# Rescheduling the router and expert stages: merged high/low router matmuls, weight splitting moved to GpSimd, combine broadcast placed after the hidden matmuls, and engine order adjusted

A Trainium2 kernel in raw Bass, reviewed for correctness before it was run.

## The reference

~~~python
import numpy as np
import jax
import jax.numpy as jnp
def _softmax(x, axis=-1):
    return jax.nn.softmax(x, axis=axis)
def _gelu(x):
    return jax.nn.gelu(x, approximate=True)
def _silu(x):
    return jax.nn.silu(x)
def _sigmoid(x):
    return jax.nn.sigmoid(x)
def _layernorm(x, axis=-1, eps=1e-05):
    m = jnp.mean(x, axis=axis, keepdims=True)
    v = jnp.var(x, axis=axis, keepdims=True)
    return (x - m) / jnp.sqrt(v + eps)
def _scatter_add(tgt, idx, src, axis=0):
    return tgt.at[idx].add(src)
def _segment_sum(src, seg, n):
    return jax.ops.segment_sum(src, seg, n)
kernel_name = 'mk_xattn_ffn_d1_seqx_r4_182020'
def setup_inputs(seed: int=0):
    np.random.seed(seed)
    _w = jnp.asarray
    def _rec_inputs():
        import jax
        import jax.numpy as jnp
        _rk = jax.random.key(seed)
        x = 0.0003765 + 1 * jax.random.normal(jax.random.fold_in(_rk, 1), (16, 256, 512), jnp.float32)
        _lenS = 256 - jax.random.randint(jax.random.fold_in(_rk, 7), (16,), 0, max(1, 256 // 4) + 1, jnp.int32)
        _lenS2 = 256 - jax.random.randint(jax.random.fold_in(_rk, 8), (16,), 0, max(1, 256 // 4) + 1, jnp.int32)
        _ctx_2048P = jax.random.normal(jax.random.fold_in(_rk, 11), (16, 16, 512), jnp.float32)
        _ctx_2048c = jax.random.dirichlet(jax.random.fold_in(_rk, 511), 0.3 * jnp.ones((16,), jnp.float32), (16, 256))
        _ctx_2048t = jnp.einsum('bsk,bkd->bsd', _ctx_2048c, _ctx_2048P)
        _ctx_2048t = _ctx_2048t * jax.lax.rsqrt(jnp.mean(jnp.square(_ctx_2048t)) + 1e-12) * 0.953939
        ctx_2048 = -0.000292821 + 1.00034 * (_ctx_2048t + 0.3 * jax.random.normal(jax.random.fold_in(_rk, 611), (16, 256, 512), jnp.float32))
        return (x, ctx_2048)
    x, ctx_2048 = _rec_inputs()
    def _L0_xattn_setup():
        import jax, jax.numpy as jnp
        import numpy as np
        key = jax.random.key(seed)
        k1, k2, k3, k4, k5 = jax.random.split(key, 5)
        B, D_MODEL, L = (2, 256, 512)
        HEAD_DIM = 8
        H = D_MODEL // HEAD_DIM
        return {'k': jax.random.normal(k1, (B, D_MODEL, L), dtype=jnp.float32), 'v': jax.random.normal(k2, (B, D_MODEL, L), dtype=jnp.float32), 'q': jax.random.normal(k3, (B, D_MODEL, L), dtype=jnp.float32), 'ssm_kernel': jax.random.normal(k4, (H, L), dtype=jnp.float32), 'D': jax.random.normal(k5, (H,), dtype=jnp.float32), 'head_dim': HEAD_DIM}
    _L0_xattn_all = _L0_xattn_setup()
    _L0_xattn_in = {k: v for k, v in _L0_xattn_all.items() if k in ('ssm_kernel', 'D')}
    del _L0_xattn_all
    def _L0_ffn_setup():
        import jax, jax.numpy as jnp
        import numpy as np
        IN_F, OUT_F = (512, 512)
        N_EXPERTS, RANK, TOP_K = (8, 128, 2)
        key = jax.random.key(seed)
        k_x, k_r, k_a, k_b = jax.random.split(key, 4)
        hidden_states = jax.random.normal(k_x, (4, 1024, IN_F), dtype=jnp.float32)
        router_w = jax.random.normal(k_r, (IN_F, N_EXPERTS), dtype=jnp.float32) * IN_F ** (-0.5)
        Wa = jax.random.normal(k_a, (N_EXPERTS, IN_F, RANK), dtype=jnp.float32) * IN_F ** (-0.5)
        Wb = jax.random.normal(k_b, (N_EXPERTS, RANK, OUT_F), dtype=jnp.float32) * RANK ** (-0.5)
        return {'hidden_states': hidden_states, 'router_w': router_w, 'Wa': Wa, 'Wb': Wb}
    _L0_ffn_all = _L0_ffn_setup()
    _L0_ffn_in = {k: v for k, v in _L0_ffn_all.items() if k in ('router_w', 'Wa', 'Wb')}
    del _L0_ffn_all
    return {'x': x, 'ctx_2048': ctx_2048, 'L0_xattn_ssm_kernel': _L0_xattn_in['ssm_kernel'], 'L0_xattn_D': _L0_xattn_in['D'], 'L0_ffn_router_w': _L0_ffn_in['router_w'], 'L0_ffn_Wa': _L0_ffn_in['Wa'], 'L0_ffn_Wb': _L0_ffn_in['Wb']}
def reference(x, ctx_2048, L0_xattn_ssm_kernel, L0_xattn_D, L0_ffn_router_w, L0_ffn_Wa, L0_ffn_Wb):
    import jax
    import jax.numpy as jnp
    def _L0_xattn_ref(k, v, q, ssm_kernel, D, head_dim):
        import jax, jax.numpy as jnp
        import numpy as np
        B, HD, L = k.shape
        H = HD // head_dim
        fft_size = 2 * L
        k_ = k.reshape(B, H, head_dim, L)
        v_ = v.reshape(B, H, head_dim, L)
        q_ = q.reshape(B, H, head_dim, L)
        kv = jnp.einsum('bhil,bhjl->bijhl', k_, v_)
        kv_f = jnp.fft.rfft(kv, n=fft_size)
        kernel_f = jnp.fft.rfft(ssm_kernel, n=fft_size)
        y = jnp.fft.irfft(kv_f * kernel_f, n=fft_size)[..., :L]
        out = y + kv * D[None, None, None, :, None]
        out = jnp.einsum('bijhl,bhil->bjhl', out, q_)
        out = jnp.transpose(out, (0, 2, 1, 3)).reshape(B, H * head_dim, L)
        return out.astype(k.dtype)
    def _L0_ffn_ref(hidden_states, router_w, Wa, Wb):
        import jax, jax.numpy as jnp
        import numpy as np
        IN_F, OUT_F = (512, 512)
        N_EXPERTS, RANK, TOP_K = (8, 128, 2)
        B, S, D = hidden_states.shape
        x = hidden_states.reshape(-1, D)
        norm = jnp.maximum(jnp.linalg.norm(x, axis=-1, keepdims=True), 1e-12)
        router_logits = x / norm @ router_w
        routing_weights = jax.nn.softmax(router_logits.astype(jnp.float32), axis=-1)
        rw, selected_experts = jax.lax.top_k(routing_weights, TOP_K)
        rw = rw / jnp.sum(rw, axis=-1, keepdims=True)
        rw = rw.astype(hidden_states.dtype)
        combine = jnp.sum(jax.nn.one_hot(selected_experts, N_EXPERTS, dtype=rw.dtype) * rw[..., None], axis=1)
        out = jnp.zeros((x.shape[0], OUT_F), dtype=hidden_states.dtype)
        for e in range(N_EXPERTS):
            out = out + combine[:, e, None] * (x @ Wa[e] @ Wb[e])
        return out.reshape(B, S, OUT_F)
    x = x + _L0_xattn_ref(ctx_2048, ctx_2048, _layernorm(x, axis=-1), L0_xattn_ssm_kernel, L0_xattn_D, 8)
    x = x + _L0_ffn_ref(_layernorm(x, axis=-1), L0_ffn_router_w, L0_ffn_Wa, L0_ffn_Wb)
    return x
_drawn_inputs = setup_inputs
def setup_inputs(seed=0):
    import zlib
    import numpy as np
    out = dict(_drawn_inputs(seed))
    spreads = {}
    factors = {'L0_ffn_router_w': 5.157, 'L0_ffn_Wa': 4.433, 'L0_ffn_Wb': 4.433}
    for name, (base, spread) in spreads.items():
        noise = np.random.default_rng([zlib.crc32(name.encode()), seed]).standard_normal(out[name].shape)
        drawn = base * np.exp(spread * noise) if base else spread * noise
        out[name] = jnp.asarray(drawn.astype(out[name].dtype))
    for name, factor in factors.items():
        out[name] = (out[name] * factor).astype(out[name].dtype)
    return out
~~~

## The kernel before

This version passed the check below.

Parts that the change does not touch are left out, as marked.

~~~python
from contextlib import ExitStack
import concourse.bass as bass
from concourse import mybir
F32 = mybir.dt.float32
F32R = mybir.dt.float32r
ALU = mybir.AluOpType
ACT = mybir.ActivationFunctionType
AX_X = mybir.AxisListType.X
P = 128
B = 16
HD = 8
H = 32
L = 512
NB = L // P
HALF = 2
BH = B // HALF
CH = HD * BH
REC = 36 * BH
D4 = 3 * CH
D0 = D4 + CH // 2
QREC = REC + 3 * BH
CREC = CH + 3 * BH
NREC = NB * HALF
G = 4
NG = H // G
HEADS = 2
E = 8
RANK = 128
EPS = 1e-5
HUGE = 3.0e38
PAD = P + L
PARTS = [(0, 0), (0, 1), (1, 0)]
TH = HEADS * P
USES = E + HEADS
FRONT = [[], [], [("T", 0)], [("T", 1)], [("L", 0)], [], [("R", 0)], []]
BACK = [[("S", 0), ("S", 1)], [("S", 2), ("S", 3)], [("S", 4), ("S", 5)], [("S", 6), ("S", 7)],
# ... lines 37 to 39 left out
def loads(g, s, ring):
    return g * (G // ring) + s // ring + 1
def before(g, s, n):
    return isinstance(g, int) and head(g, s) < n
def exists(g, s):
    return not isinstance(g, int) or 0 <= head(g, s) < H
def half_no(g, j):
    return HEADS * g + j
def half_exists(g, j):
    return not isinstance(g, int) or 0 <= half_no(g, j) < H // HEADS
def half_before(g, j, n):
    return isinstance(g, int) and half_no(g, j) < n
def tile(j, i):
    return (HEADS * j + i) % G
def expert_steps(g, s, r):
    j, p = s // HEADS, s % HEADS * NB + r
    back = [(what, j - 2, n) for what, n in BACK[p]] if half_exists(g, j - 2) else []
    front = [(what, j - 1, n) for what, n in FRONT[p]] if half_exists(g, j - 1) else []
    return back + front
SUMS = 9
ROUTE = 17
def build(nc, x_t, c_t, taps, skip, w_r, w_a, w_b, consts, select, out_t):
    padded = [nc.dram_tensor(f"padded_taps_{part}", [H, PAD], F32, kind="Internal").ap() for part in ("high", "low")]
    with ExitStack() as ctx:
        def sb(name, shape, dt=F32):
            return ctx.enter_context(nc.sbuf_tensor(name, shape, dt))
        def parts(name, shape):
            high = sb(name + "_high", shape, F32R)
            place = nc.sbuf_base
            low = sb(name + "_low", shape, F32R)
            return (high, low), nc.alloc_sbuf_tensor_at(name, shape, F32, offset=place)
        def sem(name):
            return ctx.enter_context(nc.semaphore(name))
        def bank(name):
            return ctx.enter_context(nc.psum_tensor(name, [P, 512], F32))
        cst = sb("cst", [P, P + E])
        ident, preference = cst[:, 0:P], cst[:, P:P + E]
        ones_f, ones = sb("ones_f", [40, E]), sb("ones", [40, E], F32R)
        minus_half = sb("minus_half", [P, G])
        wa, wa_f = parts("wa", [P, NB, E, RANK])
        wb, wb_f = parts("wb", [P, E, L])
        wr, wr_f = parts("wr", [P, NB, E])
        skips = sb("skips", [H, 1])
        x_in = sb("x_in", [P, G, L])
        c_in = sb("c_in", [P, 2, NREC, CREC])
        toep = [sb(f"toep{k}", [P, 2, L], F32R) for k in range(2)]
        csum4 = sb("csum4", [P, NREC, CH // 2])
        csum2 = sb("csum2", [P, NREC, CH // 4])
        half = sb("half", [P, NREC, BH])
        csum1 = sb("csum1", [P, NREC, BH])
        csum = sb("csum", [P, NREC, BH])
# ... lines 91 to 138 left out
        s_x2, s_mo2, s_dev2, s_ve2 = sem("x2_ready"), sem("mean_steps2"), sem("deviations2"), sem("var_eps2")
        s_rs2, s_nn0, s_nn, s_rl = sem("rstd2_ready"), sem("length_part"), sem("squared_length"), sem("rlength_ready")
        s_res, s_xn, s_xT, s_xev = sem("residual_kept"), sem("xn_ready"), sem("xn_transposed"), sem("xn_high")
        s_xlo = sem("xn_low")
        s_lg, s_rt, s_ex = sem("logits"), sem("routing_steps"), sem("exp_done")
        s_cT, s_cH, s_cL = sem("combine_transposed"), sem("combine_high"), sem("combine_low")
        s_cc, s_hh, s_hl = sem("combine_copied"), sem("hidden_high"), sem("hidden_low")
        s_e, s_eu = sem("expert_done"), sem("expert_used")
        s_out = [sem(f"stored{i}") for i in range(G)]
        weights = [[k[:] for k in (*wr, wr_f)]] + [[k[:, c] for k in (*wa, wa_f)] for c in range(NB)]
        weights += [[k[:, n:n + E // 2] for k in (*wb, wb_f)] for n in (0, E // 2)]
        WEIGHTS = [(0, 1), (2, 3), (4,), (5, 6)]
        block = ctx.enter_context(nc.Block())
        def run(eng, group):
            group(0)
            group(1)
            with eng.Fori(2, NG - 1) as g:
                group(g)
            group(NG - 1)
            group(NG)
        @block.sync
        def _(sp):
# ... lines 161 to 170 left out
            def load_toeplitz(g, s):
                if not before(g, s, 2):
                    sp.wait_ge(s_y, NB * (head(g, s) - 1))
                for k in range(2):
                    sp.dma_start(toep[k][:, s % 2, :].bitcast(F32), bass.AP(padded[k].tensor, head(g, s) * PAD + 1, [[1, P], [1, L]]))\
# ... lines 176 to 184 left out
            for k in range(2):
                sp.dma_start(padded[k], kpp[k].bitcast(F32)).then_inc(s_padw, 16)
            sp.dma_start(ones_f[:], select).then_inc(s_ones, 16)
            sp.dma_start(wr_f[:], w_r.rearrange("(c p) e -> p c e", p=P)).then_inc(s_load[0], 16)
            sp.wait_ge(s_padw, 32)
            load_toeplitz(0, 0)
            for c in range(NB):
                sp.dma_start(wa_f[:, c], w_a[:, c * P:(c + 1) * P, :].rearrange("e p n -> p e n"))\
                    .then_inc(s_load[1 + c], 16)
            for n in range(2):
                part = slice(n * E // 2, (n + 1) * E // 2)
# ... lines 196 to 219 left out
        def _(pool):
            def power(out, base, done):
                nc.gpsimd.tensor_tensor(out, base, minus_half[:, 0:1], ALU.pow).then_inc(done, 1)
            def shift(out, nmean, rstd, done):
                nc.gpsimd.tensor_tensor(out, nmean, rstd, ALU.mult).then_inc(done, 1)
            def prep(g, s):
                h, k = head(g, s), s % 2
                pool.wait_ge(s_c[k], 16 * loads(g, s, 2))
                if not before(g, s, 1):
                    pool.wait_ge(s_cd, h)
                c = c_in[:, k]
                nc.gpsimd.tensor_tensor(csum4[:], c[:, :, 0:32], c[:, :, 32:64], ALU.add).then_inc(s_cs, 1)
                pool.wait_ge(s_cs, 3 * h + 1)
                nc.gpsimd.tensor_tensor(csum2[:], csum4[:, :, 0:16], csum4[:, :, 16:32], ALU.add).then_inc(s_cs, 1)
                pool.wait_ge(s_cs, 3 * h + 2)
                nc.gpsimd.tensor_tensor(csum1[:], csum2[:, :, 0:8], csum2[:, :, 8:16], ALU.add).then_inc(s_cs, 1)
                pool.wait_ge(s_cs, 3 * h + 3)
                nc.gpsimd.tensor_tensor(csum[:], csum1[:], half[:], ALU.mult).then_inc(s_csum, 1)
                pool.wait_ge(s_csum, h + 1)
                if not before(g, s, 2):
                    pool.wait_ge(s_y, NB * (h - 1))
                elif s == 1:
                    pool.wait_ge(s_padw, 32)
                nc.gpsimd.tensor_tensor(
                    prod[:, k, :, D0:REC].rearrange("p n (k b) -> p n k b", b=BH),
                    c[:, :, 0:CH].rearrange("p n (k b) -> p n k b", b=BH),
                    csum[:].unsqueeze(2).to_broadcast([P, NREC, HD, BH]), ALU.subtract).then_inc(s_cd, 1)
                pool.wait_ge(s_ve1, h + 1)
                power(rstd1[:, k:k + 1], ve1[:, k:k + 1], s_rstd1)
                pool.wait_ge(s_rstd1, h + 1)
                shift(shift1[:, k:k + 1], nmean1[:, k:k + 1], rstd1[:, k:k + 1], s_sh1)
            def q_sums(g, s):
                pool.wait_ge(s_qev, 2 * head(g, s) + 2)
                q = qs[:, s % 2]
                for d in (1, 2, 3):
                    nc.gpsimd.tensor_tensor(q[:, :, (d - 1) * CH:d * CH], q[:, :, D0:D0 + CH],
                                            q[:, :, D0 + d * BH:D0 + d * BH + CH], ALU.add).then_inc(s_qs, 1)
                nc.gpsimd.tensor_tensor(q[:, :, D4:D0], q[:, :, D0:D0 + 32], q[:, :, D0 + 32:D0 + 64], ALU.add)\
                    .then_inc(s_qs, 1)
            def lengths(g, s):
                h, i = head(g, s), s % G
                pool.wait_ge(s_ve2, h + 1)
                power(rstd2[:, i:i + 1], ve2[:, i:i + 1], s_rs2)
                pool.wait_ge(s_rs2, h + 1)
                shift(shift2[:, i:i + 1], nmean2[:, i:i + 1], rstd2[:, i:i + 1], s_sh2)
                pool.wait_ge(s_nn, h + 1)
                j = s // HEADS
                if not half_before(g, j, 2):
                    pool.wait_ge(s_rt, ROUTE * (half_no(g, j) - 2) + 1)
                power(rlen[:, i:i + 1], nn2[:, i:i + 1], s_rl)
            def part_sums(g, s):
                h = head(g, s)
                pool.wait_ge(s_wt, NB * (h + 1))
                if not before(g, s, 1):
                    pool.wait_ge(s_att, h)
                nc.gpsimd.tensor_tensor(att[:], w[:, :, CH:2 * CH], w[:, :, 2 * CH:D4], ALU.add).then_inc(s_d23, 1)
            nc.gpsimd.memset(minus_half[:], -0.5).then_inc(s_half, 1)
            nc.gpsimd.memset(half[:], 0.5).then_inc(s_half, 1)
            nc.gpsimd.memset(comb_t[:].bitcast(F32), 0.0).then_inc(s_zero, 1)
            pool.wait_ge(s_half, 2)
            prep(0, 0)
            q_sums(0, 0)
            def group(g):
                for s in range(G):
                    if exists(g, s + 1):
                        prep(g, s + 1)
                    if exists(g, s - 1):
                        lengths(g, s - 1)
                    if exists(g, s + 1):
                        q_sums(g, s + 1)
                    if exists(g, s):
                        part_sums(g, s)
            run(pool, group)
        @block.scalar
        def _(act):
            def q_out(g, s):
                h = head(g, s)
                act.wait_ge(s_qT, h + 1)
                if not before(g, s, 2):
                    act.wait_ge(s_wt, NB * (h - 1))
                src = t_ps[:].rearrange("p (n c) -> p n c", n=NREC)
                nc.scalar.copy(qs[:, s % 2, :, D0:D0 + CH], src).then_inc(s_qev, 1)
                nc.scalar.copy(qs[:, s % 2, :, REC:QREC], src[:, :, 0:3 * BH]).then_inc(s_qev, 1)
            def moments(row, h, k, total, nmean, dev, steps, done):
                nc.scalar.activation(junk[:], row, ACT.Copy, accum_out=total[:, k:k + 1]).then_inc(steps, 1)
                act.wait_ge(steps, 2 * h + 1)
                nc.scalar.mul(nmean[:, k:k + 1], total[:, k:k + 1], -1.0 / L).then_inc(steps, 1)
                act.wait_ge(steps, 2 * h + 2)
                nc.scalar.activation(junk[:], row, ACT.Square, bias=nmean[:, k:k + 1], accum_out=dev[:, k:k + 1])\
                    .then_inc(done, 1)
            def moments1(g, s):
                h, k = head(g, s), s % 2
                act.wait_ge(s_x[s % G], 16 * loads(g, s, G))
                if not before(g, s, 2):
                    act.wait_ge(s_qn, h - 1)
                if not before(g, s, 3):
                    act.wait_ge(s_dev2, h - 2)
                elif h:
                    act.wait_ge(s_dev1, h)
                moments(x_in[:, s % G, :], h, k, total1, nmean1, dev1, s_mo1, s_dev1)
            def moments2(g, s):
                h, i = head(g, s), s % G
                act.wait_ge(s_x2, h + 1)
                act.wait_ge(s_dev1, min(h + 3, H) if isinstance(g, int) else h + 3)
                moments(x_in[:, i, :], h, i, total2, nmean2, dev2, s_mo2, s_dev2)
            def split_pairs(g, s):
                h, k = head(g, s), s % 2
                act.wait_ge(s_prod, h + 1)
                nc.scalar.copy(pair[0][:, k], prod[:, k]).then_inc(s_ph, 1)
            def norm(out, row, rstd, shift, done):
                nc.scalar.activation(out, row, ACT.Identity, bias=shift, scale=rstd).then_inc(done, 1)
            def norm_q(g, s):
                h, k = head(g, s), s % 2
                act.wait_ge(s_sh1, h + 1)
                if not before(g, s, 1):
                    act.wait_ge(s_qT, h)
                norm(qn[:], x_in[:, s % G, :], rstd1[:, k:k + 1], shift1[:, k:k + 1], s_qn)
            def norm_x(g, j, i):
                k, n = tile(j, i), half_no(g, j) * HEADS + i
                act.wait_ge(s_sh2, n + 1)
                if not (half_before(g, j, 1) and i == 0):
                    act.wait_ge(s_xT, n)
                norm(xn[:], x_in[:, k, :], rstd2[:, k:k + 1], shift2[:, k:k + 1], s_xn)
            def keep(g, j, i):
                k, n = tile(j, i), head(g, HEADS * j + i)
                act.wait_ge(s_x2, n + 1)
                if not half_before(g, j, 2):
                    act.wait_ge(s_out[k], 16 * (g + j // 2))
                nc.scalar.copy(res[:, k, :], x_in[:, k, :]).then_inc(s_res, 1)
            def xn_out(g, j, i):
                act.wait_ge(s_xT, half_no(g, j) * HEADS + i + 1)
                if not half_before(g, j, 2):
                    act.wait_ge(s_e, USES * (half_no(g, j) - 2) + E)
                nc.scalar.copy(xn_t[0][:, j % 2, :, i * P:(i + 1) * P], m_ps[:].rearrange("p (c t) -> p c t", c=NB))\
                    .then_inc(s_xev, 1)
            def exponentials(g, j):
                act.wait_ge(s_rt, ROUTE * half_no(g, j) + 3)
                nc.scalar.activation(ex[:], lg[:, 1], ACT.Exp).then_inc(s_ex, 1)
            def combine_high(g, j):
                act.wait_ge(s_cT, half_no(g, j) + 1)
                if half_before(g, j, 1):
                    act.wait_ge(s_zero, 1)
                else:
                    act.wait_ge(s_e, USES * (half_no(g, j) - 1) + E)
                nc.scalar.copy(comb_t[0:E, :], m_ps[0:E, 0:TH]).then_inc(s_cH, 1)
            def copy_weights(g, j, e):
                u = half_no(g, j)
                act.wait_ge(s_e, USES * u + e + 1)
                if e >= 2:
                    act.wait_ge(s_eu, USES * u + e - 1)
                nc.scalar.copy(cw[:, e % 2, :], e_ps[e % 2][:, TH:2 * TH]).then_inc(s_cc, 1)
            def hidden_high(g, j, e):
                act.wait_ge(s_eu, USES * half_no(g, j) + e + 2)
                nc.scalar.copy(hs[0][:, e:e + 2, :], hw[:, e:e + 2, :]).then_inc(s_hh, 1)
            def front(step, g, s, *n):
                if half_exists(g, s // HEADS - 1):
                    step(g, s // HEADS - 1, *n)
            def back(step, g, s, *n):
                if half_exists(g, s // HEADS - 2):
                    step(g, s // HEADS - 2, *n)
            def even_head(g, s):
                if exists(g, s + 1):
                    moments1(g, s + 1)
                back(copy_weights, g, s, 0)
                back(copy_weights, g, s, 1)
                front(keep, g, s, 0)
                if exists(g, s + 1):
                    norm_q(g, s + 1)
                if exists(g, s - 1):
                    moments2(g, s - 1)
                back(hidden_high, g, s, 0)
                back(copy_weights, g, s, 2)
                back(copy_weights, g, s, 3)
                front(norm_x, g, s, 0)
                if exists(g, s + 1):
                    q_out(g, s + 1)
                back(hidden_high, g, s, 2)
                back(copy_weights, g, s, 4)
                if exists(g, s + 1):
                    split_pairs(g, s + 1)
                back(copy_weights, g, s, 5)
                front(xn_out, g, s, 0)
                front(norm_x, g, s, 1)
                back(hidden_high, g, s, 4)
                back(copy_weights, g, s, 6)
                back(copy_weights, g, s, 7)
                front(xn_out, g, s, 1)
            def odd_head(g, s):
                back(hidden_high, g, s, 6)
                if exists(g, s + 1):
                    moments1(g, s + 1)
                    norm_q(g, s + 1)
                if exists(g, s - 1):
                    moments2(g, s - 1)
                front(keep, g, s, 1)
                front(exponentials, g, s)
                if exists(g, s + 1):
                    split_pairs(g, s + 1)
                    q_out(g, s + 1)
                front(combine_high, g, s)
            def group(g):
                for s in range(G):
                    (odd_head if s % HEADS else even_head)(g, s)
                    if before(g, s, 1):
                        act.wait_ge(s_ones, 16)
                        nc.scalar.copy(ones[:], ones_f[:]).then_inc(s_sel, 1)
                    for k in WEIGHTS[s] if before(g, s, G) else ():
                        act.wait_ge(s_load[k], 16)
                        nc.scalar.copy(weights[k][0], weights[k][2]).then_inc(s_high, 1)
            moments1(0, 0)
            norm_q(0, 0)
            split_pairs(0, 0)
            q_out(0, 0)
            run(act, group)
        @block.tensor
        def _(pe):
            def transpose_blocks(out, block_of, done):
                for n in range(NB):
                    turned = pe.matmul(out[:, n * P:(n + 1) * P], block_of(n), ident, start=(n == 0),
                                       stop=(n == NB - 1), is_transpose=True, skip_group_check=True)
                turned.then_inc(done, 1)
            def turn_q(g, s):
                h = head(g, s)
                pe.wait_ge(s_qn, h + 1)
                if not before(g, s, 2):
                    pe.wait_ge(s_x2, h - 1)
                transpose_blocks(t_ps, lambda n: qn[:, n * P:(n + 1) * P], s_qT)
            def convolve(g, s, r):
                h = head(g, s)
                if r == 0:
                    pe.wait_ge(s_t[s % 2], 32 * loads(g, s, 2))
                    pe.wait_ge(s_pair, h + 1)
                if not (before(g, s, 1) and r < 2):
                    pe.wait_ge(s_wt, NB * h + r - 1)
                for f in range(HALF):
                    for n in range(r + 1):
                        for a, b in PARTS:
                            product = pe.matmul(y_ps[r % 2][f][:, 0:REC], toep[a][:, s % 2, (r - n) * P:(r - n + 1) * P],
                                                pair[b][:, s % 2, n * HALF + f, :], start=(n == 0 and (a, b) == PARTS[0]),
                                                stop=(n == r and (a, b) == PARTS[-1]))
                product.then_inc(s_y, 1)
            def turn_attention(g, s):
                h = head(g, s)
                pe.wait_ge(s_sum, SUMS * (h + 1))
                pe.wait_ge(s_qev, 2 * min(h + 2, H) if isinstance(g, int) else 2 * (h + 2))
                transpose_blocks(t_ps, lambda n: att[:, n * HALF:(n + 1) * HALF, :], s_att)
            def turn_x(g, j, i):
                n = half_no(g, j) * HEADS + i
                pe.wait_ge(s_xn, n + 1)
                if i > 0:
                    pe.wait_ge(s_xlo, n)
                elif not half_before(g, j, 1):
                    pe.wait_ge(s_cL, half_no(g, j))
                transpose_blocks(m_ps, lambda b: xn[:, b * P:(b + 1) * P], s_xT)
            def logits(g, j):
                pe.wait_ge(s_xlo, HEADS * (half_no(g, j) + 1))
                if half_before(g, j, 1):
                    pe.wait_ge(s_low, 1)
                for i in range(HEADS):
                    for n in range(NB):
                        for a, b in PARTS:
                            product = pe.matmul(m_ps[:, i * E:(i + 1) * E], xn_t[a][:, j % 2, n, i * P:(i + 1) * P],
                                                wr[b][:, n, :], start=(i == 0 and n == 0 and (a, b) == PARTS[0]),
                                                stop=(i == HEADS - 1 and n == NB - 1 and (a, b) == PARTS[-1]),
                                                skip_group_check=True)
                product.then_inc(s_lg, 1)
            def turn_combine(u):
                pe.wait_ge(s_rt, ROUTE * (u + 1))
                for i in range(HEADS):
                    turned = pe.matmul(m_ps[0:E, i * P:(i + 1) * P], comb[:, i, :], ident, start=(i == 0),
                                       stop=(i == HEADS - 1), is_transpose=True, skip_group_check=True)
                turned.then_inc(s_cT, 1)
            def expert_bank(g, j, use):
                if use >= 2 or not half_before(g, j, 1):
                    pe.wait_ge(s_eu, USES * half_no(g, j) + use - 1)
            def hidden(g, j, e):
                if e == 0:
                    pe.wait_ge(s_cL, half_no(g, j) + 1)
                    if half_before(g, j, 1):
                        pe.wait_ge(s_sel, 1)
                        pe.wait_ge(s_low, len(weights))
                expert_bank(g, j, e)
                pe.matmul(e_ps[e % 2][:, TH:2 * TH], ones[:, e:e + 1].to_broadcast([40, P]), comb_t[:], start=True, stop=False, skip_group_check=True)
                for c in range(NB):
                    for a, b in PARTS:
                        product = pe.matmul(e_ps[e % 2][:, 0:TH], wa[a][:, c, e, :], xn_t[b][:, j % 2, c, :], start=False,
                                            stop=(c == NB - 1 and (a, b) == PARTS[-1]), skip_group_check=True)
                product.then_inc(s_e, 1)
            def outputs(g, j, i, part):
                if part == 0:
                    expert_bank(g, j, E + i)
                if i == 0:
                    pe.wait_ge(s_hl, E // 2 * half_no(g, j) + E // 4 * (part + 1))
                experts = range(part * E // 2, (part + 1) * E // 2)
                for e in experts:
                    for a, b in PARTS:
                        product = pe.matmul(e_ps[i][:], hs[a][:, e, i * P:(i + 1) * P], wb[b][:, e, :],
                                            start=(e == 0 and (a, b) == PARTS[0]), stop=(e == E - 1 and (a, b) == PARTS[-1]))
                if part == 1:
                    product.then_inc(s_e, 1)
            def experts(g, s, r):
                for what, j, n in expert_steps(g, s, r):
# ... lines 522 to 531 left out
            def group(g):
                for s in range(G):
                    for r in range(NB):
# ... lines 535 to 540 left out
                        experts(g, s, r)
            pe.wait_ge(s_const, 16)
            turn_q(0, 0)
            run(pe, group)
        @block.vector
        def _(dve):
            def var_eps(h, k, dev, ve, s_dev, s_ve):
                dve.wait_ge(s_dev, h + 1)
                nc.vector.tensor_scalar(ve[:, k:k + 1], dev[:, k:k + 1], 1.0 / L, EPS, ALU.mult, ALU.add).then_inc(s_ve, 1)
            def products_1(g, s):
                if before(g, s, 2) and s == 1:
# ... lines 552 to 572 left out
            def weigh(g, s, r):
# ... lines 574 to 582 left out
                weighted.then_inc(s_wt, 1)
            def sum_pairs(g, s, part):
                h = head(g, s)
                a = w[:, :, D0:REC]
                a2 = a.rearrange("p n (t c) -> p n t c", t=2)
                first = SUMS * h
                def add(out, in0, in1, after):
                    if after:
                        dve.wait_ge(s_sum, first + after)
                    nc.vector.tensor_tensor(out, in0, in1, ALU.add).then_inc(s_sum, 1)
                if part == 0:
                    dve.wait_ge(s_wt, NB * (h + 1))
                    add(a, a, w[:, :, 0:CH], 0)
                    add(a2, a2, w[:, :, D4:D0].unsqueeze(2).to_broadcast([P, NREC, 2, CH // 2]), 1)
# ... lines 597 to 604 left out
            def residual(g, s):
                h, i = head(g, s), s % G
                dve.wait_ge(s_att, h + 1)
                nc.vector.tensor_tensor(x_in[:, i, :], t_ps[:], x_in[:, i, :], ALU.add).then_inc(s_x2, 1)
            def lengths(g, s):
                h, i = head(g, s), s % G
                var_eps(h, i, dev2, ve2, s_dev2, s_ve2)
                dve.wait_ge(s_rs2, h + 1)
                nc.vector.scalar_tensor_tensor(nn[:, i:i + 1], rstd2[:, i:i + 1], rstd2[:, i:i + 1], dev2[:, i:i + 1],
                                               ALU.mult, ALU.mult).then_inc(s_nn0, 1)
                dve.wait_ge(s_nn0, h + 1)
                nc.vector.tensor_scalar(nn2[:, i:i + 1], nn[:, i:i + 1], 1e-24, None, ALU.max).then_inc(s_nn, 1)
            def xn_low(g, j, i):
                dve.wait_ge(s_xev, HEADS * half_no(g, j) + i + 1)
                cols = slice(i * P, (i + 1) * P)
                nc.vector.tensor_tensor(xn_t[1][:, j % 2, :, cols], m_ps[:].rearrange("p (c t) -> p c t", c=NB),
                                        xn_t[0][:, j % 2, :, cols].bitcast(F32), ALU.subtract).then_inc(s_xlo, 1)
            def scale_logits(g, j):
                u, k = half_no(g, j), tile(j, 0)
                dve.wait_ge(s_lg, u + 1)
                dve.wait_ge(s_rl, HEADS * (u + 1))
                nc.vector.tensor_tensor(lg[:, 0], m_ps[:, 0:HEADS * E].rearrange("p (i e) -> p i e", i=HEADS),
                                        rlen[:, k:k + HEADS].unsqueeze(2).to_broadcast([P, HEADS, E]), ALU.mult)\
                    .then_inc(s_rt, 1)
            def route(g, j):
                scale_logits(g, j)
                u = half_no(g, j)
                first = ROUTE * u
                done = [1]
                wide = lambda a: a.unsqueeze(2).to_broadcast([P, HEADS, E])
                lower = preference.unsqueeze(1).to_broadcast([P, HEADS, E])
                def step(ins):
                    done[0] += 1
                    ins.then_inc(s_rt, 1)
                    dve.wait_ge(s_rt, first + done[0])
                dve.wait_ge(s_rt, first + 1)
                step(nc.vector.tensor_reduce(red[:, 0], lg[:, 0], AX_X, ALU.max))
                step(nc.vector.tensor_tensor(lg[:, 1], lg[:, 0], wide(red[:, 0]), ALU.subtract))
                step(nc.vector.scalar_tensor_tensor(lg[:, 2], lg[:, 1], 0.0, lower, ALU.is_ge, ALU.mult))
                step(nc.vector.tensor_reduce(red[:, 1], lg[:, 2], AX_X, ALU.max))
                step(nc.vector.tensor_tensor(lg[:, 3], lg[:, 2], wide(red[:, 1]), ALU.is_equal))
                step(nc.vector.scalar_tensor_tensor(lg[:, 4], lg[:, 3], -HUGE, lg[:, 1], ALU.mult, ALU.add))
                step(nc.vector.tensor_reduce(red[:, 2], lg[:, 4], AX_X, ALU.max))
                step(nc.vector.tensor_tensor(lg[:, 5], lg[:, 4], wide(red[:, 2]), ALU.is_equal))
                step(nc.vector.tensor_tensor(lg[:, 2], lg[:, 5], lower, ALU.mult))
# ... lines 650 to 657 left out
            def combine_low(g, j):
                u = half_no(g, j)
                dve.wait_ge(s_cH, u + 1)
                nc.vector.tensor_tensor(comb_t[32:32 + E, :], m_ps[0:E, 0:TH], comb_t[0:E, :].bitcast(F32), ALU.subtract)\
                    .then_inc(s_cL, 1)
            def weigh_hidden(g, j, e):
                dve.wait_ge(s_cc, E * half_no(g, j) + e + 1)
                nc.vector.tensor_tensor(hw[:, e, :], e_ps[e % 2][:, 0:TH], cw[:, e % 2, :], ALU.mult)\
                    .then_inc(s_eu, 1)
            def finish(g, j, i):
                k = tile(j, i)
                dve.wait_ge(s_e, USES * half_no(g, j) + E + i + 1)
                dve.wait_ge(s_res, head(g, HEADS * j + i) + 1)
                nc.vector.tensor_tensor(res[:, k, :], e_ps[i][:], res[:, k, :], ALU.add).then_inc(s_eu, 1)
            nc.vector.memset(kp[:, 0:P], 0.0)
            dve.wait_ge(s_taps, 32)
            nc.vector.tensor_tensor(kp[:, P:P + 1], kp[:, P:P + 1], skips[:], ALU.add).then_inc(s_padd, 1)
            dve.wait_ge(s_padd, 1)
            nc.vector.tensor_copy(kpp[0], kp).then_inc(s_padd, 1)
            dve.wait_ge(s_padd, 2)
            nc.vector.tensor_tensor(kpp[1], kp, kpp[0].bitcast(F32), ALU.subtract).then_inc(s_padd, 1)
            var_eps(0, 0, dev1, ve1, s_dev1, s_ve1)
            products_1(0, 0)
            products_2(0, 0)
            split_pairs(0, 0)
            def hidden_low(g, j, e):
                dve.wait_ge(s_hh, E // 2 * half_no(g, j) + e // 2 + 1)
                nc.vector.tensor_tensor(hs[1][:, e:e + 2, :], hw[:, e:e + 2, :],
                                        hs[0][:, e:e + 2, :].bitcast(F32), ALU.subtract).then_inc(s_hl, 1)
            def front(step, g, s, *n):
                if half_exists(g, s // HEADS - 1):
                    step(g, s // HEADS - 1, *n)
            def back(step, g, s, *n):
                if half_exists(g, s // HEADS - 2):
                    step(g, s // HEADS - 2, *n)
            def even_head(g, s):
# ... lines 694 to 717 left out
                back(hidden_low, g, s, 2)
                back(weigh_hidden, g, s, 4)
                if following:
                    split_pairs(g, s + 1)
                back(weigh_hidden, g, s, 5)
                front(xn_low, g, s, 0)
                back(hidden_low, g, s, 4)
                if this:
                    weigh(g, s, 3)
                    sum_pairs(g, s, 0)
                back(weigh_hidden, g, s, 6)
                if this:
                    sum_pairs(g, s, 1)
                back(weigh_hidden, g, s, 7)
                front(xn_low, g, s, 1)
            def odd_head(g, s):
                this, following, preceding = exists(g, s), exists(g, s + 1), exists(g, s - 1)
                if following:
                    var_eps(head(g, s + 1), (s + 1) % 2, dev1, ve1, s_dev1, s_ve1)
                if preceding:
                    sum_pairs(g, s - 1, 2)
                back(hidden_low, g, s, 6)
                if this:
# ... lines 741 to 752 left out
                if this:
                    weigh(g, s, 2)
                back(finish, g, s, 0)
                if following:
                    split_pairs(g, s + 1)
                front(combine_low, g, s)
                if this:
                    weigh(g, s, 3)
                    sum_pairs(g, s, 0)
                    sum_pairs(g, s, 1)
                back(finish, g, s, 1)
            def group(g):
                for s in range(G):
                    (odd_head if s % HEADS else even_head)(g, s)
                    for k in WEIGHTS[s] if before(g, s, G) else ():
                        dve.wait_ge(s_high, k + 1)
                        high, low, whole = weights[k]
                        nc.vector.tensor_tensor(low, whole, high.bitcast(F32), ALU.subtract).then_inc(s_low, 1)
            run(dve, group)
def kernel(x, ctx_2048, L0_xattn_ssm_kernel, L0_xattn_D, L0_ffn_router_w, L0_ffn_Wa, L0_ffn_Wb):
    import numpy as np
    import concourse.bacc as bacc
    from concourse.bass_utils import run_bass_kernel_spmd
    x_t = np.asarray(x).reshape(HALF, BH, H, HD, L).transpose(2, 0, 3, 1, 4).reshape(H, P, L)
    c = np.asarray(ctx_2048).reshape(HALF, BH, H, HD, NB, P)[..., ::-1].transpose(2, 5, 4, 0, 3, 1)
    c_t = np.concatenate([c, c[:, :, :, :, 0:3]], axis=4).reshape(H, P, NREC * CREC)
    consts = np.concatenate([np.eye(P, dtype=np.float32),
                             np.tile(np.arange(E, 0, -1, dtype=np.float32), (P, 1))], axis=1)
# ... lines 781 to 788 left out
    for name, a in ins.items():
        a = np.ascontiguousarray(a)
        arrays[f"in_{name}_dram"] = a
        args.append(nc.dram_tensor(f"in_{name}_dram", a.shape, mybir.dt.from_np(a.dtype), kind="ExternalInput").ap())
    args.append(nc.dram_tensor("out_dram", [H, P, L], F32, kind="ExternalOutput").ap())
# ... lines 794 to 798 left out
~~~

## The change

The change shortens the critical path of the mixture-of-experts half. The router weights' high and low parts sit side by side, so one matmul of the high activations covers both; the vector engine scales the two partial logits and adds them. The low parts of the weights are now formed on GpSimd, and expert 0's hidden matmuls can start before the combine weights are ready, with the broadcast matmul closing each expert's group. A few scalar and vector steps are reordered so that no engine waits where it has other ready work.

~~~diff
--- before.py
+++ after.py
@@ -56,9 +56,9 @@
     back = [(what, j - 2, n) for what, n in BACK[p]] if half_exists(g, j - 2) else []
     front = [(what, j - 1, n) for what, n in FRONT[p]] if half_exists(g, j - 1) else []
     return back + front
 SUMS = 9
-ROUTE = 17
+ROUTE = 19
 def build(nc, x_t, c_t, taps, skip, w_r, w_a, w_b, consts, select, out_t):
     padded = [nc.dram_tensor(f"padded_taps_{part}", [H, PAD], F32, kind="Internal").ap() for part in ("high", "low")]
     with ExitStack() as ctx:
         def sb(name, shape, dt=F32):
@@ -77,9 +77,9 @@
         ones_f, ones = sb("ones_f", [40, E]), sb("ones", [40, E], F32R)
         minus_half = sb("minus_half", [P, G])
         wa, wa_f = parts("wa", [P, NB, E, RANK])
         wb, wb_f = parts("wb", [P, E, L])
-        wr, wr_f = parts("wr", [P, NB, E])
+        wr, wr_f = sb("wr", [P, NB, 2, E], F32R), sb("wr_f", [P, NB, E])
         skips = sb("skips", [H, 1])
         x_in = sb("x_in", [P, G, L])
         c_in = sb("c_in", [P, 2, NREC, CREC])
         toep = [sb(f"toep{k}", [P, 2, L], F32R) for k in range(2)]
@@ -144,11 +144,11 @@
         s_cT, s_cH, s_cL = sem("combine_transposed"), sem("combine_high"), sem("combine_low")
         s_cc, s_hh, s_hl = sem("combine_copied"), sem("hidden_high"), sem("hidden_low")
         s_e, s_eu = sem("expert_done"), sem("expert_used")
         s_out = [sem(f"stored{i}") for i in range(G)]
-        weights = [[k[:] for k in (*wr, wr_f)]] + [[k[:, c] for k in (*wa, wa_f)] for c in range(NB)]
+        weights = [(wr[:, :, 0], wr[:, :, 1], wr_f[:])] + [[k[:, c] for k in (*wa, wa_f)] for c in range(NB)]
         weights += [[k[:, n:n + E // 2] for k in (*wb, wb_f)] for n in (0, E // 2)]
-        WEIGHTS = [(0, 1), (2, 3), (4,), (5, 6)]
+        WEIGHTS = [(0, 1), (2, 3), (4, 5), (6,)]
         block = ctx.enter_context(nc.Block())
         def run(eng, group):
             group(0)
             group(1)
@@ -264,9 +264,9 @@
                 shift(shift2[:, i:i + 1], nmean2[:, i:i + 1], rstd2[:, i:i + 1], s_sh2)
                 pool.wait_ge(s_nn, h + 1)
                 j = s // HEADS
                 if not half_before(g, j, 2):
-                    pool.wait_ge(s_rt, ROUTE * (half_no(g, j) - 2) + 1)
+                    pool.wait_ge(s_rt, ROUTE * (half_no(g, j) - 2) + 2)
                 power(rlen[:, i:i + 1], nn2[:, i:i + 1], s_rl)
             def part_sums(g, s):
                 h = head(g, s)
                 pool.wait_ge(s_wt, NB * (h + 1))
@@ -288,8 +288,12 @@
                     if exists(g, s + 1):
                         q_sums(g, s + 1)
                     if exists(g, s):
                         part_sums(g, s)
+                    for k in WEIGHTS[s] if before(g, s, G) else ():
+                        pool.wait_ge(s_high, k + 1)
+                        high, low, whole = weights[k]
+                        nc.gpsimd.tensor_tensor(low, whole, high.bitcast(F32), ALU.subtract).then_inc(s_low, 1)
             run(pool, group)
         @block.scalar
         def _(act):
             def q_out(g, s):
@@ -352,9 +356,9 @@
                     act.wait_ge(s_e, USES * (half_no(g, j) - 2) + E)
                 nc.scalar.copy(xn_t[0][:, j % 2, :, i * P:(i + 1) * P], m_ps[:].rearrange("p (c t) -> p c t", c=NB))\
                     .then_inc(s_xev, 1)
             def exponentials(g, j):
-                act.wait_ge(s_rt, ROUTE * half_no(g, j) + 3)
+                act.wait_ge(s_rt, ROUTE * half_no(g, j) + 5)
                 nc.scalar.activation(ex[:], lg[:, 1], ACT.Exp).then_inc(s_ex, 1)
             def combine_high(g, j):
                 act.wait_ge(s_cT, half_no(g, j) + 1)
                 if half_before(g, j, 1):
@@ -376,19 +380,26 @@
                     step(g, s // HEADS - 1, *n)
             def back(step, g, s, *n):
                 if half_exists(g, s // HEADS - 2):
                     step(g, s // HEADS - 2, *n)
+            def split_weights(g, s):
+                if before(g, s, 1):
+                    act.wait_ge(s_ones, 16)
+                    nc.scalar.copy(ones[:], ones_f[:]).then_inc(s_sel, 1)
+                for k in WEIGHTS[s] if before(g, s, G) else ():
+                    act.wait_ge(s_load[k], 16)
+                    nc.scalar.copy(weights[k][0], weights[k][2]).then_inc(s_high, 1)
             def even_head(g, s):
                 if exists(g, s + 1):
                     moments1(g, s + 1)
                 back(copy_weights, g, s, 0)
                 back(copy_weights, g, s, 1)
                 front(keep, g, s, 0)
                 if exists(g, s + 1):
                     norm_q(g, s + 1)
+                back(hidden_high, g, s, 0)
                 if exists(g, s - 1):
                     moments2(g, s - 1)
-                back(hidden_high, g, s, 0)
                 back(copy_weights, g, s, 2)
                 back(copy_weights, g, s, 3)
                 front(norm_x, g, s, 0)
                 if exists(g, s + 1):
@@ -403,12 +414,14 @@
                 back(hidden_high, g, s, 4)
                 back(copy_weights, g, s, 6)
                 back(copy_weights, g, s, 7)
                 front(xn_out, g, s, 1)
+                split_weights(g, s)
             def odd_head(g, s):
+                if exists(g, s + 1):
+                    moments1(g, s + 1)
                 back(hidden_high, g, s, 6)
                 if exists(g, s + 1):
-                    moments1(g, s + 1)
                     norm_q(g, s + 1)
                 if exists(g, s - 1):
                     moments2(g, s - 1)
                 front(keep, g, s, 1)
@@ -416,17 +429,12 @@
                 if exists(g, s + 1):
                     split_pairs(g, s + 1)
                     q_out(g, s + 1)
                 front(combine_high, g, s)
+                split_weights(g, s)
             def group(g):
                 for s in range(G):
                     (odd_head if s % HEADS else even_head)(g, s)
-                    if before(g, s, 1):
-                        act.wait_ge(s_ones, 16)
-                        nc.scalar.copy(ones[:], ones_f[:]).then_inc(s_sel, 1)
-                    for k in WEIGHTS[s] if before(g, s, G) else ():
-                        act.wait_ge(s_load[k], 16)
-                        nc.scalar.copy(weights[k][0], weights[k][2]).then_inc(s_high, 1)
             moments1(0, 0)
             norm_q(0, 0)
             split_pairs(0, 0)
             q_out(0, 0)
@@ -476,13 +484,12 @@
                 if half_before(g, j, 1):
                     pe.wait_ge(s_low, 1)
                 for i in range(HEADS):
                     for n in range(NB):
-                        for a, b in PARTS:
-                            product = pe.matmul(m_ps[:, i * E:(i + 1) * E], xn_t[a][:, j % 2, n, i * P:(i + 1) * P],
-                                                wr[b][:, n, :], start=(i == 0 and n == 0 and (a, b) == PARTS[0]),
-                                                stop=(i == HEADS - 1 and n == NB - 1 and (a, b) == PARTS[-1]),
-                                                skip_group_check=True)
+                        for a in range(2):
+                            product = pe.matmul(m_ps[:, 2 * i * E:(2 * i + 2 - a) * E], xn_t[a][:, j % 2, n, i * P:(i + 1) * P],
+                                                wr[:, n, 0:2 - a, :], start=(i == 0 and n == 0 and a == 0),
+                                                stop=(i == HEADS - 1 and n == NB - 1 and a == 1), skip_group_check=True)
                 product.then_inc(s_lg, 1)
             def turn_combine(u):
                 pe.wait_ge(s_rt, ROUTE * (u + 1))
                 for i in range(HEADS):
@@ -492,20 +499,21 @@
             def expert_bank(g, j, use):
                 if use >= 2 or not half_before(g, j, 1):
                     pe.wait_ge(s_eu, USES * half_no(g, j) + use - 1)
             def hidden(g, j, e):
+                if e == 0 and half_before(g, j, 1):
+                    pe.wait_ge(s_low, len(weights))
+                expert_bank(g, j, e)
+                for c in range(NB):
+                    for a, b in PARTS:
+                        product = pe.matmul(e_ps[e % 2][:, 0:TH], wa[a][:, c, e, :], xn_t[b][:, j % 2, c, :],
+                                            start=(c == 0 and (a, b) == PARTS[0]), stop=False, skip_group_check=True)
                 if e == 0:
                     pe.wait_ge(s_cL, half_no(g, j) + 1)
                     if half_before(g, j, 1):
                         pe.wait_ge(s_sel, 1)
-                        pe.wait_ge(s_low, len(weights))
-                expert_bank(g, j, e)
-                pe.matmul(e_ps[e % 2][:, TH:2 * TH], ones[:, e:e + 1].to_broadcast([40, P]), comb_t[:], start=True, stop=False, skip_group_check=True)
-                for c in range(NB):
-                    for a, b in PARTS:
-                        product = pe.matmul(e_ps[e % 2][:, 0:TH], wa[a][:, c, e, :], xn_t[b][:, j % 2, c, :], start=False,
-                                            stop=(c == NB - 1 and (a, b) == PARTS[-1]), skip_group_check=True)
-                product.then_inc(s_e, 1)
+                pe.matmul(e_ps[e % 2][:, TH:2 * TH], ones[:, e:e + 1].to_broadcast([40, P]), comb_t[:],
+                          start=False, stop=True, skip_group_check=True).then_inc(s_e, 1)
             def outputs(g, j, i, part):
                 if part == 0:
                     expert_bank(g, j, E + i)
                 if i == 0:
@@ -622,23 +630,25 @@
             def scale_logits(g, j):
                 u, k = half_no(g, j), tile(j, 0)
                 dve.wait_ge(s_lg, u + 1)
                 dve.wait_ge(s_rl, HEADS * (u + 1))
-                nc.vector.tensor_tensor(lg[:, 0], m_ps[:, 0:HEADS * E].rearrange("p (i e) -> p i e", i=HEADS),
-                                        rlen[:, k:k + HEADS].unsqueeze(2).to_broadcast([P, HEADS, E]), ALU.mult)\
-                    .then_inc(s_rt, 1)
+                for part in range(2):
+                    nc.vector.tensor_tensor(lg[:, 4 + part], m_ps[:, 0:2 * HEADS * E].rearrange("p (i k e) -> p i k e", i=HEADS, e=E)[:, :, part],
+                                            rlen[:, k:k + HEADS].unsqueeze(2).to_broadcast([P, HEADS, E]), ALU.mult)\
+                        .then_inc(s_rt, 1)
             def route(g, j):
                 scale_logits(g, j)
                 u = half_no(g, j)
                 first = ROUTE * u
-                done = [1]
+                done = [2]
                 wide = lambda a: a.unsqueeze(2).to_broadcast([P, HEADS, E])
                 lower = preference.unsqueeze(1).to_broadcast([P, HEADS, E])
                 def step(ins):
                     done[0] += 1
                     ins.then_inc(s_rt, 1)
                     dve.wait_ge(s_rt, first + done[0])
-                dve.wait_ge(s_rt, first + 1)
+                dve.wait_ge(s_rt, first + 2)
+                step(nc.vector.tensor_tensor(lg[:, 0], lg[:, 4], lg[:, 5], ALU.add))
                 step(nc.vector.tensor_reduce(red[:, 0], lg[:, 0], AX_X, ALU.max))
                 step(nc.vector.tensor_tensor(lg[:, 1], lg[:, 0], wide(red[:, 0]), ALU.subtract))
                 step(nc.vector.scalar_tensor_tensor(lg[:, 2], lg[:, 1], 0.0, lower, ALU.is_ge, ALU.mult))
                 step(nc.vector.tensor_reduce(red[:, 1], lg[:, 2], AX_X, ALU.max))
@@ -723,13 +733,14 @@
                 front(xn_low, g, s, 0)
                 back(hidden_low, g, s, 4)
                 if this:
                     weigh(g, s, 3)
+                back(weigh_hidden, g, s, 6)
+                if this:
                     sum_pairs(g, s, 0)
-                back(weigh_hidden, g, s, 6)
+                back(weigh_hidden, g, s, 7)
                 if this:
                     sum_pairs(g, s, 1)
-                back(weigh_hidden, g, s, 7)
                 front(xn_low, g, s, 1)
             def odd_head(g, s):
                 this, following, preceding = exists(g, s), exists(g, s + 1), exists(g, s - 1)
                 if following:
@@ -758,17 +769,14 @@
                 front(combine_low, g, s)
                 if this:
                     weigh(g, s, 3)
                     sum_pairs(g, s, 0)
+                back(finish, g, s, 1)
+                if this:
                     sum_pairs(g, s, 1)
-                back(finish, g, s, 1)
             def group(g):
                 for s in range(G):
                     (odd_head if s % HEADS else even_head)(g, s)
-                    for k in WEIGHTS[s] if before(g, s, G) else ():
-                        dve.wait_ge(s_high, k + 1)
-                        high, low, whole = weights[k]
-                        nc.vector.tensor_tensor(low, whole, high.bitcast(F32), ALU.subtract).then_inc(s_low, 1)
             run(dve, group)
 def kernel(x, ctx_2048, L0_xattn_ssm_kernel, L0_xattn_D, L0_ffn_router_w, L0_ffn_Wa, L0_ffn_Wb):
     import numpy as np
     import concourse.bacc as bacc
~~~

## The check

The check is the build for the chip, then a run in the instruction-level simulator with its race detector on. The run must end, and the outputs must be finite and agree with the reference within bounds. The ways it can end:

A. it passes
B. a data race: two accesses to the same memory (SBUF, PSUM or DRAM) that nothing orders, a PSUM bank conflict among them
C. a semaphore race: a wait that different increments can meet, or an increment or clear that is not ordered with a wait and can change what the wait sees
D. deadlock or hang: instructions wait on each other for ever, whether the build finds the cycle, the simulator stops, or the run times out
E. NaN or inf turns up in an output or on the way
F. wrong values: finite, but they differ from the reference by more than the check allows
G. a read of memory that was never written or still holds another tile's data, or an access out of bounds
H. the build refuses the kernel: no space, an operand or instruction that the hardware rules do not allow, or a check of the builder such as low-precision accumulation
I. the chip stops the program with an error

## The review, before the run

**Routing counts.** `scale_logits` now increments `s_rt` twice and one add step is new, so a half gives 17 + 2 = 19, which equals `ROUTE = 19`.
- `lg[:, 1]` is finished by scale, scale, add, reduce, subtract. That is count 5, and `exponentials` waits for `+ 5`.
- `rlen` is free after both scalings, and Pool waits for `+ 2`.
- `turn_combine` waits for `ROUTE * (u + 1)`.
- All increments come from the vector engine in order.
- `lg[:, 4]` and `lg[:, 5]` were already slots of `lg`. Every visible reader of them goes through `step`, which waits for its own completion.

**Logits in PSUM.** Head `i` owns columns 16i to 16i+15.
- With `a=0`, 16 columns receive xh·wh and xh·wl. With `a=1`, 8 columns add xl·wh.
- The single `start=True` clears the bank's written bits (PSUM page of the Trainium skill). The first write to columns 16–31 therefore overwrites and later ones add.
- The rearrange "p (i k e)" has strides 16, 8, 1 and matches this layout. All 32 columns read are written.
- The right operand is now three-dimensional, [128, 2, 8], against a flat output of 16 columns. The element counts agree. The old code already passes a three-dimensional left operand in `turn_attention`, but shows no such right operand.

**Hidden matmuls.** The first `wa` product now carries `start`, and the broadcast into columns 256–511 has `start=False`. Its bits are clear, so it overwrites. This mirrors the old arrangement.
- `s_e` sits on the last matmul, so `copy_weights` still sees both halves of the bank complete, and `combine_high` the last read of `comb_t`.
- Reading `xn_t` before `s_cL` is safe. The tensor engine has already passed `pe.wait_ge(s_xlo, HEADS * (half_no(g, j) + 1))` in `logits` for that half.
- `expert_bank` still precedes the first write. For expert 0 it needs 10u − 1, which is `finish(0)` of the previous half.
- `s_sel` and `s_cL` precede the first read of `ones` and `comb_t`.

**Weight split on GpSimd.** `WEIGHTS` covers 0 to 6 once each, so `s_low` reaches 7 = `len(weights)`, with GpSimd as its only producer.
- `s_high` orders the scalar copy and, through it, the load. The in-place `wa` and `wb` subtraction stays elementwise.
- Pool now waits for the scalar engine at the end of each of the first four heads. In head s the scalar engine needs `prep(s+1)` and `lengths(s-1)` from Pool, both issued before that wait. `part_sums(s)` also precedes it, so there is no cycle.
- `logits` needs `s_low` 1 at head 3, available after head 0. Expert 0 needs 7 at head 4, available after head 3.
- A float32r output on GpSimd is new in the visible code. The vector engine used the same instruction form.

**Reordering.** In `odd_head`, `moments1` ahead of `hidden_high` 6 is safe. The vector engine already waits for that head's `s_dev1` before `hidden_low` 6.
- Moving `weigh_hidden` 6 and 7 and `finish` 1 ahead of sums is safe. The only visible cross-engine reader of `s_sum` is `turn_attention`, which needs all nine, and part 2 runs in the next head.
- `junk` keeps its writer order.

**Least trusted place.** `back(hidden_high, g, s, 0)` now precedes `moments2(g, s - 1)`. It waits for `weigh_hidden` 1. If the vector engine ran `lengths(g, s - 1)`, which waits for `s_dev2`, before `weigh_hidden` 1, the two engines would deadlock. Those lines are left out. `lengths` needs the residual and a full moments pass, while experts 0 and 1 are issued at r = 0, so the safe order is much more likely.

**Space and numerics.** `wr_f` is no longer an alias, which costs 128 bytes per partition. A rough sum of the buffers leaves a few KiB. Scaling before adding changes only the last bits.

Chances: A 80, B 3, C 1, D 6, E 1, F 2, G 1, H 5, I 1.

Forecast: A

## The result

The version passed the check.

## Which parts matter

Each of these was run through the same check:

- the change without its part at lines 268 to 356 (from `pool.wait_ge(s_rt, ROUTE * (half_no(g, j) - 2) + 1)`) of the kernel before: deadlocked ("DeadlockException: Deadlock detected! / simulate(): machine quiescent with 56 timeline(s) still parked — deadlock: /   core 0 I-102: parked on SemWait { wait: SyncWait { sync_type: semaphore, id: 155, ant_name: Some("residual_kept"), wait_mode: sem_ge_imm, wait_value: Some(2), wait_reg: None }, receive_overhead_ns: 0 }")
- the change without its part at lines 423 to 496 (from `if before(g, s, 1):`) of the kernel before: was refused by the build ("AssertionError: matmul contraction dimension (K) mismatch: lhsT has 128, rhs has 4 /   line 153, in run: group(0) /   line 549, in group: experts(g, s, r)")
- the change without its part at lines 500 to 633 (from `pe.wait_ge(s_low, len(weights))`) of the kernel before: deadlocked ("DeadlockException: Deadlock detected! / simulate(): machine quiescent with 58 timeline(s) still parked — deadlock: /   core 0 I-105: parked on SemWait { wait: SyncWait { sync_type: semaphore, id: 143, ant_name: Some("conv_done"), wait_mode: sem_ge_imm, wait_value: Some(16), wait_reg: None }, receive_overhead_ns: 0 }")

## Why

**Routing counts.** Per half, `scale_logits` adds 2 to `s_rt` where it added 1, and the new add step adds 1, so 17 becomes `ROUTE = 19`. `done = [2]`, `dve.wait_ge(s_rt, first + 2)`, Pool's `+ 2` and the scalar engine's `+ 5` all follow from that.

The run without lines 500 to 633 shows the coupling. It restores one increment in `scale_logits` and `done = [1]`, but keeps the wait for `first + 2`. In the vector engine's order the single scaling comes first, then the wait, then the add step. At the first half the count is 1, the wait asks for 2, and the next increment stands behind that same wait. The printed waiter on "conv_done" at 16 is one of 58. The path from the router to it goes through left-out lines.

That run also keeps the new early `wa` loop beside the old one. It therefore says nothing separate about the new hidden order.

**Weight split.** `s_low` has one producer, the Pool loop, because the vector engine's loop is deleted. `WEIGHTS` names 0 to 6 once each, so the count ends at 7, which equals `len(weights)`.

The run without lines 268 to 356 removes the Pool loop while the vector loop stays deleted, so nothing increments `s_low`. `logits` comes before `hidden` for a half on the tensor engine, and its `pe.wait_ge(s_low, 1)` can never be met. The printed waiter on "residual_kept" at 2 is one of 56 and fits a downstream stall, though the lines between are left out. The same part also restores the old `+ 1` and `+ 3`; the run ends before it can judge those.

**Router layout.** `wr` is now one tensor `[P, NB, 2, E]`. The run without lines 423 to 496 restores `wr[b][:, n, :]`, which now indexes the partition dimension and leaves `NB` = 4 rows. The build answers "lhsT has 128, rhs has 4". The layout and the matmul loop must change together.

In the full change, head i owns columns 16i to 16i+15. One `start` clears the bank's bits, as the Trainium skill's PSUM page describes, so the second head's first write overwrites and later ones add. Reading with `"p (i k e) -> p i k e"` picks the two halves. Had the second head's offset stayed at `i * E`, its sums would have landed on the first head's low part (not run).

**Hidden group.** The `start` moved with the order: the first `wa` product clears the bank's written bits, then the broadcast overwrites columns 256 to 511 because their bits are clear. Leaving `start=False` on that first product would have added to the earlier use's sums (not run). The `s_e` increment moved to the broadcast, so `copy_weights` still waits for the broadcast's write, and `combine_high` and `xn_out` for the last reads of `comb_t` and `xn_t`. `expert_bank` still precedes the first write, and `xn_t` is covered by the `s_xlo` wait in `logits`.

**Pool waiting for the scalar engine.** In head s, Pool issues `prep`, `lengths`, `q_sums` and `part_sums` before it waits on `s_high`. The scalar engine's `split_weights` comes last in head s, after its uses of Pool's results for that head. Putting Pool's wait ahead of `prep(g, s + 1)` would close a cycle through `norm_q` (not run).

**Not settled.** No run isolates the scalar and vector reorderings, or the new hidden order. For those the evidence is the pass itself. The vector lines that bear on `back(hidden_high, g, s, 0)` before `moments2` are left out.

## On a chip

Whether the new GpSimd subtraction into float32r gives the same bits on silicon as in the simulator is left open, and nothing shown settles it. The accumulation groups rest on written-bit rules that the Trainium skill's PSUM page reports as measured on trn2, with no error raised if they are broken, so a chip run needs a comparison against the reference.

## The review in hindsight

The forecast was right. Counting both sides of each changed semaphore decided it: "17 + 2 = 19" with the waits at 2 and 5, and `s_low` reaching 7 "with GpSimd as its only producer". Two of the left-out runs deadlock where exactly those counts are broken.

The column layout of the merged logits was also worked out with strides, and the place of the `start` flag was checked against the bank's bits.

The choice of `back(hidden_high, g, s, 0)` before `moments2` as the least trusted place was fair. It gave a real cycle that would need one particular vector order, and said that the lines that fix that order are left out.

One statement went beyond what can be checked: "A rough sum of the buffers leaves a few KiB." Many buffer declarations fall in left-out lines, so no such sum can be completed. The extra 128 bytes per partition for `wr_f` do follow from the code, and the build accepted them.

## What to carry to other kernels

When a change adds a step to a counted chain, recount the increments, the per-trip total, the starting counter and every engine's wait together; one increment against a wait for two stops an engine whose next increment stands behind that wait. When a semaphore's only producer moves to another engine, check that exactly one engine still raises it and that the total meets the largest wait. When two operands are merged into one tensor, find every old index, since the same expression may now pick the partition dimension. When the order of the matmuls that share one clearing flag changes, move that flag to the new first matmul and the completion increment to the new last one.
